# A change to a kernel

A Trainium2 kernel in raw Bass. Each change is traced through the code before it is run; then its result is given, and at the end why.

## The inputs

From the reference program:

~~~python
kernel_name = 'mk_decoder_postln_d1_seqx_r2_d1cd95'
~~~

The reference program's inputs, by name, type and shape:

~~~text
x: float32 [4, 1024, 512]
ctx_1024: float32 [4, 1024, 512]
L0_attn_wq: float32 [512, 1024]
L0_attn_wk: float32 [512, 1024]
L0_attn_wv: float32 [512, 1024]
L0_attn_wo: float32 [1024, 512]
L0_attn_rel_emb: float32 [32, 16]
L0_xattn_Wq: float32 [512, 512]
L0_xattn_bq: float32 [512]
L0_xattn_Wk: float32 [512, 512]
L0_xattn_bk: float32 [512]
L0_xattn_Wv: float32 [512, 512]
L0_xattn_bv: float32 [512]
L0_xattn_Er: float32 [1024, 32]
L0_ffn_Wg: float32 [512, 16]
L0_ffn_bg: float32 [16]
L0_ffn_w1: float32 [16, 512, 512]
L0_ffn_b1: float32 [16, 1]
L0_ffn_w2: float32 [16, 512, 512]
L0_ffn_b2: float32 [16, 1]
L0_ffn_w3: float32 [16, 512, 512]
L0_ffn_b3: float32 [16, 1]
~~~

## The kernel

This version passes the check below. Parts that the changes do not touch are left out, as marked.

~~~python
from contextlib import ExitStack
import numpy as np
import concourse.bass as bass
from concourse import mybir
F32 = mybir.dt.float32
F32R = mybir.dt.float32r
U32 = mybir.dt.uint32
ALU = mybir.AluOpType
ACT = mybir.ActivationFunctionType
AX = mybir.AxisListType
P = 128
S, D = 1024, 512
DC = D // P
ST = S // P
HALF = 512
HEADS = 16
DKV = 64
PAIRS = HEADS // 2
INNER = HEADS * DKV
IC = INNER // P
BUCKETS = 32
LINE = 2 * S
TOEP = 2 * S - P
DH = 32
QUADS = HEADS * DH // P
HPQ = P // DH
VW = DH + 2
TP = 2 * ST
QG = 2 * P
XT = HPQ * ST
LEAD = 7
XSCALE = float(DH) ** -0.5
E, TOPK = 16, 128
EPS = 1e-5
BIG = 3.0e38
EXTRA = 2
WXN = 3 * DC * P + EXTRA
def decoder_layer(nc, x, xT, cT, wqkv, wo, rel, onehot, wx, bv, erT, wg, bg, w1, b1, w2, b2, w3, b3,
                  row_base, ident_in, out):
    B = x.shape[0]
    ROWS = B * E
    with ExitStack() as ctx:
        def dram(name, shape):
            return nc.dram_tensor(name, shape, F32, kind="Internal").ap()
        lines_d = dram("lines_d", [HEADS, LINE])
        rows_d = dram("rows_d", [HEADS, P, LINE])
        skew_d = dram("skew_d", [XT, P * S])
        x2_d = dram("x2_d", [B * S, D])
        y_d = dram("y_d", [B * S, D])
        logit_d = dram("logit_d", [B, E, S])
        def sem(name):
            return ctx.enter_context(nc.semaphore(name))
        psum = ctx.enter_context(nc.psum_tensor("psum", [P, 8, HALF], F32))
        SLOT = [psum[:, 0:2, :].rearrange("p a n -> p (a n)"), psum[:, 2:4, :].rearrange("p a n -> p (a n)")]
        PT = [psum[:, 4, :], psum[:, 5, :]]
        OB = [psum[:, 6, :], psum[:, 7, :]]
        const_loaded = sem("const_loaded")
        line_made = sem("line_made")
        line_copied = sem("line_copied")
        line_stored = sem("line_stored")
        ones_set = sem("ones_set")
        xt_loaded = sem("xt_loaded")
        xr_loaded = sem("xr_loaded")
        wo_loaded = sem("wo_loaded")
        ct_loaded = sem("ct_loaded")
        w_loaded = sem("w_loaded")
        wx_loaded = sem("wx_loaded")
        table_loaded = [sem("table_a_loaded"), sem("table_b_loaded")]
        xt_free = sem("xt_free")
        w_free = sem("w_free")
        wx_free = sem("wx_free")
        wo_free = sem("wo_free")
        ct_free = sem("ct_free")
        table_free = [sem("table_a_free"), sem("table_b_free")]
        proj_for_act = sem("proj_for_act")
        proj_for_dve = sem("proj_for_dve")
        scores_ready = sem("scores_ready")
        rel_ready = sem("rel_ready")
        pt_for_act = sem("pt_for_act")
        pt_for_dve = sem("pt_for_dve")
        o_ready = sem("o_ready")
        y_ready = sem("y_ready")
        logits_ready = sem("logits_ready")
        hi_ready = sem("hi_ready")
        er_ready = sem("er_ready")
        q_split = sem("q_split")
        k_split = sem("k_split")
        q_stacked = [sem(f"q_stacked{i}") for i in range(HPQ)]
        k_stacked = [sem(f"k_stacked{i}") for i in range(HPQ)]
        slot_read = sem("slot_read")
        probs_scaled = sem("probs_scaled")
        evac_by_act = sem("evac_by_act")
        evac_by_dve = sem("evac_by_dve")
        y_added = sem("y_added")
        probs_ready = sem("probs_ready")
        pt_by_act = sem("pt_by_act")
        pt_by_dve = sem("pt_by_dve")
        o_free = sem("o_free")
        norm_ready = sem("norm_ready")
        logits_copied = sem("logits_copied")
        max_ready = sem("max_ready")
        sums_inverted = sem("sums_inverted")
        pt_hi_ready = sem("pt_hi_ready")
        o_low_copied = sem("o_low_copied")
        var_ready = sem("var_ready")
        root_ready = sem("root_ready")
        rel_copied = sem("rel_copied")
        rel_buf_free = sem("rel_buf_free")
        rel_stored = [sem(f"rel_stored{i}") for i in range(4)]
        skew_loaded = [sem(f"skew_loaded{i}") for i in range(4)]
        skew_free = sem("skew_free")
        masked = sem("masked")
        x2_ready = sem("x2_ready")
        x2_stored = sem("x2_stored")
        logits_out = sem("logits_out")
        dve_self = sem("dve_self")
        def sbp(name, shape, dt=F32):
            return ctx.enter_context(nc.sbuf_tensor(name, shape, dt))
        ident = sbp("ident", [P, P])
        wg_sb = sbp("wg_sb", [P, DC, E])
        bg_sb = sbp("bg_sb", [E, 1])
        bias1 = sbp("bias1", [P, E])
        bias2 = sbp("bias2", [P, E])
        bias3 = sbp("bias3", [P, E])
        base_sb = sbp("base_sb", [B * E, 1])
        stats = sbp("stats", [P, ST, 6])
        mv = sbp("mv", [P, ST, 2])
        veps = sbp("veps", [P, ST])
        root = sbp("root", [P, ST])
        inv = sbp("inv", [P, ST])
        rstd = sbp("rstd", [P, ST])
        attn = ExitStack()
        def sb(name, shape, dt=F32):
            return attn.enter_context(nc.sbuf_tensor(name, shape, dt))
        xt = sb("xt", [P, DC, S])
        xr = sb("xr", [P, ST, D])
        wct = sb("wct", [P, DC * S])
        wo_sb = wct[:, :].rearrange("p (c n) -> p c n", c=IC)
        ct = wct[:, :].rearrange("p (c n) -> p c n", c=DC)
        w_all = sb("w_all", [P, WXN])
        w_sb = w_all[:, 0:3 * DC * P].rearrange("p (a c n) -> p a c n", a=3, c=DC)
        wx_sb = w_all
        wxw = wx_sb[:, 0:3 * DC * P].rearrange("p (a c n) -> p a c n", a=3, c=DC)
        table = [sb("table_a", [P, TOEP]), sb("table_b", [P, TOEP])]
        stack = sb("stack", [P, 2 * HPQ, S], F32R)
        vt = sb("vt", [P, ST, 2, P], F32R)
        vx = sb("vx", [P, ST, HPQ, VW])
        sc = [sb(f"sc{i}", [P, S]) for i in range(4)]
        nmax = sb("nmax", [P, 4])
        ptx = [sc[3], sb("ptx", [P, S])]
        pts = sb("pts", [P, 4, ST, QG], F32R)
        pt_hi, pt_lo = ([pts[:, 2 * part + i, :, :] for i in range(2)] for part in range(2))
        o_low = sb("o_low", [P, 2, QG])
        psums = sb("psums", [P, 4])
        pinv = sb("pinv", [P, 4])
        big = sb("big", [P, IC, S])
        relb = [big[:, i, :] for i in range(4)]
        skw = [big[:, 4 + i, :] for i in range(4)]
        er_stack = sb("er_stack", [P, S], F32R)
        bv_sb = sb("bv_sb", [P, D])
        rx = sb("rx", [P, 2])
        lg = sc[1][0:E, :]
        er_raw = sc[1]
        q_hi, q_lo = (table[i][:, 0:S].bitcast(F32R) for i in range(2))
        k_hi, k_lo = (pts[:, i, 0:4, :].rearrange("p a n -> p (a n)") for i in range(2))
        HI, LO = (slice(0, DKV), slice(DKV, P)), (slice(DKV, P), slice(0, DKV))
        q_st = [stack[:, h, :] for h in range(2)]
        kh_st = [stack[:, 2 + h, :] for h in range(2)]
        kl_st = [stack[:, 4 + h, :] for h in range(2)]
        rel_sb = sc[0][0:BUCKETS, 0:HEADS]
        onehot_sb = big[0:BUCKETS, 0:2, :].rearrange("p a n -> p (a n)").rearrange("p (c n) -> p c n", c=4)
        line_sb = big[0:HEADS, 2:4, :].rearrange("p a n -> p (a n)").rearrange("p (c n) -> p c n", c=4)
        block = attn.enter_context(nc.Block())
        def width(t):
            return P * (t + 1)
        def wide_before(i):
            return (ST - 4) * (i // ST) + max(0, i % ST - 4)
        OX, REL = OB[0][:, 0:VW], OB[1]
        CONSTS = [(ident[:, :], ident_in), (wg_sb[:, :, :], wg.rearrange("(c p) e -> p c e", p=P)),
                  (bg_sb[:, :], bg.rearrange("(e a) -> e a", a=1)),
                  (bias1[:, :], b1.rearrange("e a -> a e").to_broadcast([P, E])),
                  (bias2[:, :], b2.rearrange("e a -> a e").to_broadcast([P, E])),
                  (bias3[:, :], b3.rearrange("e a -> a e").to_broadcast([P, E])),
                  (base_sb[:, :], row_base), (bv_sb[:, :], bv.rearrange("(a d) -> a d", a=1).to_broadcast([P, D])),
                  (rel_sb, rel), (onehot_sb, onehot.rearrange("b (c n) -> b c n", c=4))] + \
                 [(er_raw[DH * i:DH * i + DH, :], erT) for i in range(HPQ)]
        NCONST = 16 * len(CONSTS)
        @block.sync
        def _(sp):
            with nc.allow_non_contiguous_dma(reason="small constants"):
                for dst, src in CONSTS:
                    sp.dma_start(dst, src).then_inc(const_loaded, 16)
            sp.wait_ge(line_copied, 1)
            sp.dma_start(lines_d, line_sb.rearrange("h c n -> h (c n)")).then_inc(line_stored, 16)
            for free in (xt_free, w_free, wx_free, *table_free):
                sp.sem_inc(free, 1)
            sp.sem_inc(wo_free, QUADS)
            sp.sem_inc(skew_free, 4)
            with sp.Fori(0, B) as b:
                sp.wait_ge(xt_free, 1)
                sp.sem_inc(xt_free, -1)
                sp.dma_start(xt[:, :, :], xT[bass.ds(b, 1), :, :].rearrange("a p n -> (a p) n")
                             .rearrange("p (c n) -> p c n", c=DC)).then_inc(xt_loaded, 16)
                sp.dma_start(xr[:, :, :], x[bass.ds(b, 1), :, :].rearrange("a (t p) d -> p (a t) d", p=P)
                             ).then_inc(xr_loaded, 16)
                sp.wait_ge(wo_free, QUADS)
                sp.sem_inc(wo_free, -QUADS)
                sp.dma_start(wo_sb, wo.rearrange("(c p) n -> p c n", p=P)).then_inc(wo_loaded, 16)
                with sp.Fori(0, PAIRS) as hp:
                    sp.wait_ge(w_free, 1)
                    sp.sem_inc(w_free, -1)
                    sp.dma_start(w_all[:, 0:3 * DC * P],
                                 wqkv[bass.ds(hp, 1), :, :].rearrange("a p n -> (a p) n")
                                 ).then_inc(w_loaded, 16)
                    sp.wait_ge(line_stored, 16 * (HEADS + 1))
                    for i in range(2):
                        sp.wait_ge(table_free[i], 1)
                        sp.sem_inc(table_free[i], -1)
                        base = rows_d[bass.ds(2 * hp + i, 1), :, :].rearrange("a p n -> a (p n)")
                        skewed = base[:, P - 1:P - 1 + P * (LINE - 1)].rearrange("a (p n) -> (a p) n", n=LINE - 1)
                        sp.dma_start(table[i][:, :], skewed[:, 0:TOEP]).then_inc(table_loaded[i], 16)
                sp.wait_ge(ct_free, 1)
                sp.sem_inc(ct_free, -1)
                sp.dma_start(ct, cT[bass.ds(b, 1), :, :].rearrange("a p n -> (a p) n")
                             .rearrange("p (c n) -> p c n", c=DC)).then_inc(ct_loaded, 16)
                with sp.Fori(0, QUADS) as qd:
                    sp.wait_ge(wx_free, 1)
                    sp.sem_inc(wx_free, -1)
                    sp.dma_start(wx_sb[:, :], wx[bass.ds(qd, 1), :, :].rearrange("a p n -> (a p) n")
                                 ).then_inc(wx_loaded, 16)
                    def stack_part(parts, at, h, r, stacked):
                        sp.dma_start(stack[DH * r:DH * r + DH, at + h, :].bitcast(F32),
                                     parts[r][DH * h:DH * h + DH, :].bitcast(F32)).then_inc(stacked[h], 16)
                    k_parts = (k_hi, k_hi, k_lo, k_lo)
                    sp.wait_ge(q_split, 1)
                    sp.sem_inc(q_split, -1)
                    for h in range(HPQ):
                        for r in range(HPQ):
                            stack_part((q_hi, q_lo, q_hi, q_lo), 0, h, r, q_stacked)
                    sp.wait_ge(k_split, 1)
                    sp.sem_inc(k_split, -1)
                    for r in range(HPQ):
                        stack_part(k_parts, HPQ, 0, r, k_stacked)
                    LAG = 3
                    for i in range(XT + LAG):
                        if i < XT:
                            w = width(i % ST)
                            sp.wait_ge(rel_copied, i + 1)
                            sp.dma_start(skew_d[i, 0:P * w].rearrange("(p n) -> p n", n=w),
                                         relb[i % 4][:, 0:w]).then_inc(rel_stored[i % 4], 16)
                        h, r = i // ST + 1, i % ST - 3
                        if h < HPQ and 0 <= r < HPQ:
                            stack_part(k_parts, HPQ, h, r, k_stacked)
                        j = i - LAG
                        if j >= 0:
                            w = width(j % ST)
                            sp.wait_ge(rel_stored[j % 4], 16 * (j // 4 + 1))
                            sp.sem_inc(rel_buf_free, 1)
                            sp.wait_ge(skew_free, j + 1)
                            skewed = skew_d[j, P - 1:P - 1 + P * (w - 1)].rearrange("(p n) -> p n", n=w - 1)
                            src = bass.AP(tensor=skewed.tensor, offset=skewed.offset, ap=[[w - 1, P], [1, w]])
                            sp.dma_start(skw[j % 4][:, 0:w], src).then_inc(skew_loaded[j % 4], 16)
                    sp.sem_inc(rel_copied, -XT)
                    sp.sem_inc(skew_free, -XT)
                    for i in range(4):
                        sp.sem_inc(rel_stored[i], -16 * (XT // 4))
                sp.wait_ge(x2_ready, 1)
                sp.sem_inc(x2_ready, -1)
                for dst in (x2_d, y_d):
                    sp.dma_start(dst[bass.ds(b * S, S), :].rearrange("(t p) d -> p t d", p=P), xr[:, :, :]
                                 ).then_inc(x2_stored, 16)
                sp.wait_ge(logits_out, 1)
                sp.sem_inc(logits_out, -1)
                sp.dma_start(logit_d[bass.ds(b, 1), :, :].rearrange("a e n -> (a e) n"), lg
                             ).then_inc(x2_stored, 16)
                sp.wait_ge(x2_stored, 48)
                sp.sem_inc(x2_stored, -48)
        @block.gpsimd
        def _(pool):
            pool.memset(vx[:, :, :, DH:VW], 1.0).then_inc(ones_set, 1)
            with pool.Fori(0, B) as b:
                with pool.Fori(0, PAIRS):
                    for k in range(TP):
                        pool.wait_ge(sums_inverted, k + 1)
                        pool.tensor_scalar(sc[k % 4][:, :], sc[k % 4][:, :], pinv[:, k % 4:k % 4 + 1], 1.0,
                                           ALU.mult, ALU.mult).then_inc(probs_scaled, 1)
                    pool.sem_inc(sums_inverted, -TP)
                with pool.Fori(0, QUADS) as qd:
                    for i in range(XT):
                        t = i % ST
                        pool.wait_ge(skew_loaded[i % 4], 16 * (i // 4 + 1))
                        last = skw[i % 4][:, P * t:P * t + P]
                        pool.affine_select(out=last, in_=last, compare_op=ALU.is_ge, fill=-BIG, base=0,
                                           pattern=[[-1, P]], channel_multiplier=1).then_inc(masked, 1)
                    for i in range(4):
                        pool.sem_inc(skew_loaded[i], -16 * (XT // 4))
        @block.scalar
        def _(act):
            def exp_tile(k, buf, n, skewed=False, sums=None):
                act.wait_ge(max_ready, k + 1)
                if skewed:
                    act.sem_inc(skew_free, 1)
                act.activation(sc[buf][:, 0:n], sc[buf][:, 0:n], ACT.Exp, bias=nmax[:, buf:buf + 1],
                               scale=-1.0, accum_out=sums).then_inc(probs_ready, 1)
            def root_of_variance():
                act.wait_ge(var_ready, 1)
                act.sem_inc(var_ready, -1)
                act.activation(root[:, :], veps[:, :], ACT.Sqrt).then_inc(root_ready, 1)
            def even_transposes():
                for t in range(0, ST, 2):
                    act.wait_ge(pt_for_act, t // 2 + 1)
                    act.copy(xt[:, :, P * t:P * t + P], PT[0].rearrange("p (c n) -> p c n", c=DC)
                             ).then_inc(pt_by_act, 1)
                act.sem_inc(pt_for_act, -(ST // 2))
            act.wait_ge(line_made, 1)
            act.copy(line_sb, psum[0:HEADS, 0:4, :]).then_inc(line_copied, 1)
            act.wait_ge(line_stored, 16)
            for h in range(HEADS):
                act.dma_start(rows_d[h], lines_d[h:h + 1, :].to_broadcast([P, LINE])).then_inc(line_stored, 16)
            act.sem_inc(rel_buf_free, 4)
            act.wait_ge(const_loaded, NCONST)
            with act.Fori(0, B):
                with act.Fori(0, PAIRS):
                    act.wait_ge(proj_for_act, 1)
                    for h in range(2):
                        ins = act.copy(q_st[h][HI[h], :], SLOT[0][HI[h], :])
                    ins.then_inc(hi_ready, 1)
                    act.wait_ge(proj_for_act, 2)
                    for h in range(2):
                        for where in (HI[h], LO[h]):
                            ins = act.copy(kh_st[h][where, :], SLOT[1][HI[h], :])
                    ins.then_inc(hi_ready, 1)
                    for n in range(2):
                        act.wait_ge(proj_for_act, 3 + n)
                        for h in range(2):
                            ins = act.copy(vt[:, 4 * n:4 * n + 4, h, HI[h]],
                                           PT[n].rearrange("p (t h d) -> p t h d", t=4, h=2)[:, :, h, :])
                        ins.then_inc(hi_ready, 1)
                    act.sem_inc(proj_for_act, -4)
                    for k in range(TP + 5):
                        if k >= 6 and k % 2 == 0:
                            g = (k - 6) // 2
                            h = g // 4
                            act.wait_ge(o_ready, g + 1)
                            act.copy(o_low[HI[h], g % 2, :], OB[g % 2][LO[h], 0:QG]).then_inc(o_low_copied, 1)
                        if 3 <= k < TP + 3:
                            j = k - 3
                            q = P * (j % 2)
                            for half in range(2):
                                act.wait_ge(pt_for_act, 2 * j + half + 1)
                                act.copy(pt_hi[j // 2 % 2][:, 4 * half:4 * half + 4, q:q + P],
                                         PT[half].rearrange("p (c n) -> p c n", c=4)).then_inc(pt_hi_ready, 1)
                        if k < TP:
                            exp_tile(k, k % 4, S, sums=psums[:, k % 4:k % 4 + 1])
                            if k < 3:
                                act.sem_inc(slot_read, 1)
                            if k % ST == ST - 1:
                                act.sem_inc(table_free[k // ST], 1)
                    act.sem_inc(max_ready, -TP)
                    act.sem_inc(pt_for_act, -2 * TP)
                    act.sem_inc(o_ready, -TP // 2)
                root_of_variance()
                even_transposes()
                with act.Fori(0, QUADS):
                    for n, hi in enumerate((q_hi, k_hi)):
                        act.wait_ge(proj_for_act, n + 1)
                        act.activation(hi, SLOT[n], ACT.Identity, bias=wx_sb[:, WXN - 2 + n:WXN - 1 + n]
                                       ).then_inc(hi_ready, 1)
                    act.sem_inc(proj_for_act, -2)
                    def copy_rel(i, n):
                        m = min(HALF, width(i % ST) - n)
                        if i >= XT or m <= 0:
                            return
                        act.wait_ge(rel_ready, i + wide_before(i) + n // HALF + 1)
                        if n == 0:
                            act.wait_ge(rel_buf_free, i + 1)
                        act.copy(relb[i % 4][:, n:n + m], REL[:, 0:m]).then_inc(evac_by_act, 1)
                    for i in range(LEAD):
                        copy_rel(i, 0)
                        copy_rel(i, HALF)
                    for i in range(XT + 2):
                        copy_rel(i + LEAD, 0)
                        if 1 <= i < XT + 1:
                            exp_tile(i - 1, (i - 1) % 3, width((i - 1) % ST), skewed=True)
                        copy_rel(i + LEAD, HALF)
                        j = i - 2
                        if j >= 0 and j % ST >= 4:
                            w = width(j % ST)
                            act.wait_ge(pt_for_act, wide_before(j) + 1)
                            act.copy(ptx[j % 2][:, HALF:w], PT[1][:, 0:w - HALF]).then_inc(pt_by_act, 1)
                    act.sem_inc(max_ready, -XT)
                    act.sem_inc(pt_for_act, -wide_before(XT))
                    act.sem_inc(rel_ready, -(XT + wide_before(XT)))
                    act.sem_inc(rel_buf_free, -XT)
                root_of_variance()
                even_transposes()
        @block.vector
        def _(dve):
            def done(ins):
                ins.then_inc(dve_self, 1)
                dve.wait_ge(dve_self, 1)
                dve.sem_inc(dve_self, -1)
            def normalize_rows():
                for t in range(ST):
                    ins = dve.bn_aggr(mv[:, t, :], stats[:, t, :])
                done(ins)
                dve.tensor_scalar(veps[:, :], mv[:, :, 1], EPS, None, ALU.add).then_inc(var_ready, 1)
                dve.wait_ge(root_ready, 1)
                dve.sem_inc(root_ready, -1)
                done(dve.reciprocal(inv[:, :], root[:, :]))
                done(dve.tensor_tensor(inv[:, :], inv[:, :], veps[:, :], ALU.mult))
                done(dve.tensor_tensor(root[:, :], root[:, :], inv[:, :], ALU.add))
                done(dve.tensor_scalar(root[:, :], root[:, :], 0.5, None, ALU.mult))
                done(dve.reciprocal(rstd[:, :], root[:, :]))
                for t in range(ST):
                    dve.tensor_scalar(xr[:, t, :], xr[:, t, :], mv[:, t, 0:1], rstd[:, t:t + 1],
                                      ALU.subtract, ALU.mult).then_inc(norm_ready, 1)
            def odd_transposes():
                for t in range(1, ST, 2):
                    dve.wait_ge(pt_for_dve, t // 2 + 1)
                    dve.tensor_copy(xt[:, :, P * t:P * t + P], PT[1].rearrange("p (c n) -> p c n", c=DC)
                                    ).then_inc(pt_by_dve, 1)
                dve.sem_inc(pt_for_dve, -(ST // 2))
            dve.wait_ge(ones_set, 1)
            dve.wait_ge(const_loaded, NCONST)
            done(dve.tensor_copy(er_stack[:, :], er_raw[:, :]))
            dve.tensor_tensor(er_stack[DKV:P, :], er_raw[DKV:P, :], er_stack[DKV:P, :].bitcast(F32), ALU.subtract
                              ).then_inc(er_ready, 1)
            with dve.Fori(0, B):
                with dve.Fori(0, PAIRS) as hp:
                    dve.wait_ge(hi_ready, 1)
                    for h in range(2):
                        ins = dve.tensor_tensor(q_st[h][LO[h], :], SLOT[0][HI[h], :],
                                                q_st[h][HI[h], :].bitcast(F32), ALU.subtract)
                    ins.then_inc(evac_by_dve, 1)
                    dve.wait_ge(hi_ready, 2)
                    for h in range(2):
                        for where in (HI[h], LO[h]):
                            ins = dve.tensor_tensor(kl_st[h][where, :], SLOT[1][HI[h], :],
                                                    kh_st[h][HI[h], :].bitcast(F32), ALU.subtract)
                        ins.then_inc(evac_by_dve, 1)
                    for k in range(TP + 5):
                        if k < TP:
                            h, t = k // ST, k % ST
# ... lines 445 to 557 left out
        def _(pe):
# ... lines 559 to 578 left out
            with pe.Fori(0, B):
                pe.wait_ge(xt_loaded, 16)
                pe.sem_inc(xt_loaded, -16)
                def project_qk(n):
                    if n == 0:
                        pe.wait_ge(w_loaded, 16)
                        pe.sem_inc(w_loaded, -16)
                    for c in range(DC):
                        mm = pe.matmul(psum[:, n, :], w_sb[:, n // 2, c, :],
                                       xt[:, c, HALF * (n % 2):HALF * (n % 2) + HALF], start=(c == 0),
                                       stop=(c == DC - 1))
                    if n % 2 == 1:
                        mm.then_inc(proj_for_act, 1)
# ... lines 592 to 664 left out
                with pe.Fori(0, QUADS):
                    def project(a, src):
                        for n in range(2):
                            for c in range(DC):
                                mm = pe.matmul(psum[:, 2 * a + n, :], wxw[:, a, c, :],
                                               src[:, c, HALF * n:HALF * n + HALF], start=(c == 0), stop=(c == DC - 1))
                        return mm
# ... lines 672 to 690 left out
                    for n in range(2):
# ... lines 692 to 696 left out
                        mm.then_inc(proj_for_dve, 1)
                    for i in range(LEAD):
                        relative(i, 0)
                        relative(i, HALF)
                    for i in range(XT + 4):
                        if i + LEAD == XT:
                            pe.wait_ge(evac_by_act, XT + wide_before(XT))
                            pe.sem_inc(evac_by_act, -(XT + wide_before(XT)))
                            pe.sem_inc(rel_copied, 1)
                        if i < XT:
# ... lines 707 to 722 left out
                            mm.then_inc(scores_ready, 1)
                        relative(i + LEAD, 0)
                        if i >= 4:
                            j = i - 4
# ... lines 727 to 735 left out
                            mm.then_inc(o_ready, 1)
                        relative(i + LEAD, HALF)
                        if 2 <= i < XT + 2:
                            j = i - 2
# ... lines 740 to 769 left out
        def sf(name, shape, dt=F32):
            return ffn.enter_context(nc.sbuf_tensor(name, shape, dt))
# ... lines 772 to 794 left out
        BANK = [psum[:, i, :] for i in range(8)]
# ... lines 796 to 818 left out
        def store_rows(sp, b):
            sp.wait_ge(fin_ready, b + 1)
            sp.dma_start(out[b].rearrange("(t p) d -> p t d", p=P), fin[b % 2][:, :, :]
                         ).then_inc(fin_stored[b % 2], 16)
# ... lines 823 to 846 left out
            def gather(e):
                pool.tensor_copy(idx_g[:, :], rows[:, :, bass.ds(e, 1)].rearrange("p b a -> p (b a)")
                                 ).then_inc(idx_copied, 1)
                pool.wait_ge(idx_copied, 1)
                pool.sem_inc(idx_copied, -1)
                for b in range(B):
                    pool.indirect_dma_start(tok[:, b, :], None, x2_d,
                                            bass.IndirectOffsetOnAxis(ap=idx_g[:, b:b + 1], axis=0)
                                            ).then_inc(gathered[b], 16)
# ... lines 856 to 877 left out
        def _(act):
            act.wait_ge(row_max_ready, 1)
            act.activation(pr[:, :], pr[:, :], ACT.Exp, bias=rmax[:, :], accum_out=rsum[:, :]
                           ).then_inc(row_exp_ready, 1)
            for b in range(B):
                act.wait_ge(fin_var, b + 1)
                act.activation(froot[:, b % 2, :], fve[:, b % 2, :], ACT.Sqrt).then_inc(fin_root, 1)
        @block2.vector
        def _(dve):
            def done(ins):
                ins.then_inc(dve_self, 1)
                dve.wait_ge(dve_self, 1)
                dve.sem_inc(dve_self, -1)
# ... lines 891 to 911 left out
            NT = B * P
# ... lines 913 to 954 left out
        def _(pe):
# ... lines 956 to 958 left out
            NT = B * P
# ... lines 960 to 993 left out
_BUCKETS, _FAR = 32, 128
def _bucket_of_distance():
    rel = np.arange(-(S - 1), S + 1)
    n, half = np.abs(rel), _BUCKETS // 2
    exact = half // 2
    far = exact + (np.log(np.maximum(n, 1).astype(np.float32) / np.float32(exact))
                   / np.float32(np.log(_FAR / exact)) * np.float32(half - exact)).astype(np.int32)
    bucket = (rel > 0) * half + np.where(n < exact, n, np.minimum(far, half - 1))
    return (np.arange(_BUCKETS)[:, None] == bucket[None, :]).astype(np.float32)
def kernel(**inputs):
# ... lines 1004 to 1007 left out
    def columns(t):
        return t.reshape(nb, S, DC, P).transpose(0, 3, 2, 1).reshape(nb, P, DC * S)
    def chunks(w, groups):
        return w.reshape(DC, P, groups, P).transpose(2, 1, 0, 3)
# ... lines 1012 to 1023 left out
    for name, v in arrays.items():
        v = np.ascontiguousarray(v)
        feeds[f"{name}_dram"] = v
        aps[name] = nc.dram_tensor(f"{name}_dram", v.shape, mybir.dt.from_np(v.dtype), kind="ExternalInput").ap()
    out = nc.dram_tensor("out_dram", (nb, S, D), F32, kind="ExternalOutput").ap()
# ... lines 1029 to 1032 left out
~~~

## The check

Each version is built for the chip and then run in the instruction-level simulator with its race detector on. The run must end, and the outputs must be finite and agree with the reference within bounds. A version can fail by a data race, a semaphore race, a deadlock, NaN or inf, wrong values, a read of memory that it has not written, or a refusal by the build. The simulator fills memory that was never written with NaN and refuses most reads of bytes that still belong to an earlier tile.

## Change 1, to the kernel above

~~~diff
--- before.py
+++ after.py
@@ -28,7 +28,7 @@
 TP = 2 * ST
 QG = 2 * P
 XT = HPQ * ST
-LEAD = 7
+LEAD = 8
 XSCALE = float(DH) ** -0.5
 E, TOPK = 16, 128
 EPS = 1e-5
~~~

### Trace

1. The diff has one hunk: `LEAD = 7` becomes `LEAD = 8`. It touches the ACT prologue and `copy_rel(i + LEAD, ...)`, the PE prologue and `relative(i + LEAD, ...)`, and the PE test `if i + LEAD == XT`. The objects behind it are `relb` (four buffers), `skw` (four buffers), the REL bank (PSUM bank 7), and the semaphores `rel_ready`, `evac_by_act`, `rel_copied`, `rel_buf_free`, `rel_stored`, `skew_loaded` and `skew_free`. No shape or space changes.

2. Constants: HPQ = 4, ST = 8, so XT = 32. The body of `relative` is left out, so its waits on `evac_by_act` and its part in raising `rel_copied` are not taken as known. The printed end case moves from PE trip 25 to trip 24, where `relative(32, 0)` would lie beyond XT. The wait there, `evac_by_act >= XT + wide_before(XT)`, is 32 + 16 = 48 in both versions, so that constant is independent of LEAD.

3. Buffer accounting. `act.sem_inc(rel_buf_free, 4)` sets the start value. `copy_rel(n, 0)` does `act.wait_ge(rel_buf_free, i + 1)`, so copy n needs n - 3 increments from SP, that is SP's step j = n - 4. SP does `sp.wait_ge(rel_stored[j % 4], ...)`, `sp.sem_inc(rel_buf_free, 1)`, then `sp.wait_ge(skew_free, j + 1)`, with j = i - 3. The increment for j comes before the skew wait of j, but after the skew waits of all smaller j.

4. Skew accounting. `sp.sem_inc(skew_free, 4)` sets 4. The printed addition per tile is in `exp_tile`: `if skewed: act.sem_inc(skew_free, 1)`. SP subtracts XT per quad, which 32 such exps balance exactly, leaving 4 again. Skew wait j therefore needs j - 3 exps begun, the last being exp(j - 4).

5. Is the longer prologue itself possible? ACT copies 0 to 7 before its first exp. Copy 7 needs `rel_buf_free >= 8`, so j = 0 to 3 must have incremented. Step j = 3 is in SP trip 6, which needs `rel_copied >= 7`; copies 0 to 6 precede copy 7. Skew waits j = 0, 1, 2 need at most 3, and 4 is present. The prologue's buffer waits can be met.

6. ACT trip i = 0: `copy_rel(8, 0)` needs `rel_buf_free >= 9`, the increment of j = 4 in SP trip 7. The skew wait before it, j = 3, needs 4 and is met. The store in that trip needs copies up to 7, already made. Copy 8 passes; no exp runs in this trip since the guard is `1 <= i`. SP, having incremented, now stands at the skew wait of j = 4: `skew_free >= 5`, with value 4.

7. ACT trip i = 1: the order in the body is `copy_rel(i + LEAD, 0)`, then `exp_tile(i - 1, ...)`. The call `copy_rel(9, 0)` needs `rel_buf_free >= 10`, that is the increment of j = 5 in SP trip 8. SP cannot reach trip 8, since it is held in trip 7 at `skew_free >= 5`. The fifth unit comes from exp(0), which ACT issues only after copy 9. ACT waits for SP and SP waits for ACT.

8. Can another line release it? `rel_buf_free` has only the initial 4 and SP's 32, against ACT's `-XT`. `skew_free` balances as in step 4, so an additional giver in omitted lines would break the count at every quad. The waits stand in each engine's own instruction stream, so later instructions of that stream do not pass them.

9. The old value as a check: with 7, trip i copies i + 7, needing j = i + 3, which lies behind skew wait j = i + 2, needing i - 1 exps. Before exp(i - 1), exactly exps 0 to i - 2 have begun, which is i - 1. The margin is zero. With 8 the need is i exps against i - 1 begun, one short from trip 1 onward.

10. Could a race come first? `relb[9 % 4]` is not rewritten without its credit, and `relb[0]` was stored before copies 4 and 8 by the same credit. The REL bank hand-over lies in left-out lines, but both sides print the same tile order. Nothing printed loses an ordering.

11. Forecast: the run stops in the first quad of the first batch, with ACT at `rel_buf_free >= 10` and SP at `skew_free >= 5`. The cycle follows from counts and program order, so it holds on every schedule. A deadlock is expected.

Verdict before the run: it deadlocks (chance of passing: 2 in 100).

### Result

The version deadlocked.

~~~text
DeadlockException: Deadlock detected!
simulate(): machine quiescent with 8 timeline(s) still parked — deadlock:
  Core 0: ACT waits for SP, SP waits for ACT.
  The program has branches, so an instruction said to be still to come may never run.
  Core 0: ACT is stuck at I-818 (TensorCopy, kernel.py:377): rel_buf_free (Sem159) is 9 and must be >= 10. SP I-177 (EventSemaphore, just before kernel.py:262) adds 1 on each pass of its loop, and SP is stuck in that loop at I-206; 31 more instructions would add to it.
  Core 0: SP is stuck at I-206 (DMACopy, kernel.py:262): skew_free (Sem168) is 4 and must be >= 5. ACT I-820 (EventSemaphore, just before kernel.py:303) would add 1, but comes 1 instruction after I-818, where ACT is stuck; 31 more instructions would add to it.
  Core 0: DVE is stuck at I-1432 (EventSemaphore, just before kernel.py:521): scores_ready (Sem122) is 2 and must be >= 3. PE I-2087 (Matmult, kernel.py:609) adds 1 on each pass of its loop, and PE is stuck in that loop at I-3156; 63 more instructions would add to it; DVE I-1286 (EventSemaphore, just after kernel.py:481) has lowered it.
  Core 0: PE is stuck at I-3156 (Matmult, kernel.py:721): probs_ready (Sem146) is 0 and must be >= 1. ACT I-638 (Activation, kernel.py:303) adds 1 on each pass of its loop, and ACT is stuck in that loop at I-818; 47 more instructions would add to it; DVE I-1287 (EventSemaphore, just after kernel.py:481) has lowered it.
  ... the rest is left out
~~~

## Trying a fix

Step 7 found this fault. The message agrees: ACT stands at `rel_buf_free` 9 of 10, SP at `skew_free` 4 of 5. A repair must let SP return each `relb` buffer one skew wait earlier; adding a credit would let ACT overwrite an unstored buffer.

~~~diff
--- before.py
+++ after.py
@@ -243,5 +243,5 @@
                         stack_part(k_parts, HPQ, 0, r, k_stacked)
                     LAG = 3
-                    for i in range(XT + LAG):
+                    for i in range(XT + LAG + 1):
                         if i < XT:
                             w = width(i % ST)
@@ -253,8 +253,10 @@
                             stack_part(k_parts, HPQ, h, r, k_stacked)
                         j = i - LAG
+                        if 0 <= j < XT:
+                            sp.wait_ge(rel_stored[j % 4], 16 * (j // 4 + 1))
+                            sp.sem_inc(rel_buf_free, 1)
+                        j = i - LAG - 1
                         if j >= 0:
                             w = width(j % ST)
-                            sp.wait_ge(rel_stored[j % 4], 16 * (j // 4 + 1))
-                            sp.sem_inc(rel_buf_free, 1)
                             sp.wait_ge(skew_free, j + 1)
                             skewed = skew_d[j, P - 1:P - 1 + P * (w - 1)].rearrange("(p n) -> p n", n=w - 1)
~~~

Copy i + 8 now needs the credit of j = i + 4, behind skew wait i + 3. That wait needs i - 1 exps, exactly those begun. Each skew read still follows its full `rel_stored` wait, one trip earlier; all 32 credits and loads remain. Skew load j now waits for `rel_copied >= j + 5`, which the eight-tile lead likely supplies. The new risk is a dependence on LEAD in the left-out PE lines, where `relative` now enters the next head at its first row tile. Chance of passing: 87 in 100.

The patched version passed the check.

The run confirms the separate lags at `LEAD = 8`: no deadlock, race or wrong value, though the patched version was not run on a chip. The patch cures the fault. It gives up one trip of load-ahead, since the load into `skw` for tile j now follows the store of tile j + 4. One number in the forecast is wrong: the credit of j = i + 4 is given in SP trip i + 7, behind skew wait i + 2, not i + 3. Wait i + 2 needs `skew_free >= i + 3`, so i - 1 exps as stated; wait i + 3 would need i. The patched loop again has no margin. The word "must" was also too strong: by the same counts, placing `exp_tile` before the first `copy_rel` of an ACT trip would supply the missing exp, though that order was not run. That `rel_copied` rises early enough for the later skew loads rests on left-out PE lines, so only the passing run answers it. No other printed place needs the same mend.

## Why change 1 failed

The deciding rule, two streams each blocked before the increment the other needs, comes from the code. Before the change, tile i + 7 needed i - 1 exps, exactly those begun, so a lead of seven tiles protected these lines with no margin. A chip would hang too, since the Trainium skill counts an unsatisfiable set of semaphore waits among hang causes.

The trace in hindsight. The forecast was right. Steps 6 and 7 decided it and hold, and step 9 recounts the margin correctly: zero at 7, one short at 8 from trip 1. Step 8 excluded further givers by a balance argument while some lines are left out; the message settles this, naming I-177 and I-820 with 31 more each. Step 10 leaned on the left-out REL hand-over between PE and ACT; the failing run stopped too early to test all of it, but the patched version ran to the end at lead 8 with no race reported. The DVE and PE waits are downstream of ACT, as I-3156 waits for `probs_ready` from ACT.

To carry over. When a software-pipeline lead is lengthened, count for a mid-loop trip how many credits the early producer needs from buffers freed by the consumer later in the same stream, and include the waits of the engine that relays those credits.
